# A change to a kernel

A Trainium2 kernel in raw Bass. Each change is traced through the code before it is run; then its result is given, and at the end why.

## The inputs

The reference program's inputs, by name, type and shape:

~~~text
L0_attn_x: float32 [8, 512, 128]
L0_attn_w_in: float32 [128, 128]
L0_attn_log_lambda: float32 [128]
L0_attn_w_out: float32 [128, 128]
L0_attn_D_skip: float32 [128]
L0_attn_ln1_g: float32 [128]
L0_attn_ln1_b: float32 [128]
L0_attn_ln2_g: float32 [128]
L0_attn_ln2_b: float32 [128]
L0_attn_w1: float32 [256, 128]
L0_attn_b1: float32 [256]
L0_attn_w2: float32 [128, 256]
L0_attn_b2: float32 [128]
L0_ffn_router_w: float32 [8, 128]
L0_ffn_w1: float32 [8, 256, 128]
L0_ffn_w2: float32 [8, 128, 256]
L1_attn_Wq: float32 [128, 128]
L1_attn_Wk: float32 [128, 128]
L1_attn_Wv: float32 [128, 128]
L1_attn_Wo: float32 [128, 128]
L1_ffn_gate_w: float32 [128, 8]
L1_ffn_bias: float32 [8]
L1_ffn_up_w: float32 [8, 128, 512]
L1_ffn_up_b: float32 [8, 512]
L1_ffn_down_w: float32 [8, 512, 128]
L1_ffn_down_b: float32 [8, 128]
L1_ffn_sw_up: float32 [128, 512]
L1_ffn_sb_up: float32 [512]
L1_ffn_sw_down: float32 [512, 128]
L1_ffn_sb_down: float32 [128]
~~~

## The kernel

This version passes the check below. Parts that the changes do not touch are left out, as marked.

~~~python
import concourse.bass as bass
from concourse import mybir
from contextlib import ExitStack
# ... lines 4 to 9 stand in the diff
P = 128
B, T = 8, 512
TB = T // P
NT = B * TB
E = 8
F0 = 2
# ... lines 16 to 21 stand in the diff
NEG = -1e30
BIG = 3e38
VEC = ['L0_attn_log_lambda', 'L0_attn_D_skip', 'L0_attn_ln1_g', 'L0_attn_ln1_b', 'L0_attn_ln2_g',
       'L0_attn_ln2_b', 'L0_attn_b1', 'L1_ffn_sb_up']
LAM, DSK, G1, B1V, G2, B2V, HB, SBU = 0, 1, 2, 3, 4, 5, 6, 8
# ... lines 27 to 29 left out
def hold(eng, sem, count):
    eng.wait_ge(sem, count)
    if not isinstance(count, int):
        eng.sem_inc(hold.pace[eng.engine])
def setup(nc, s, A, sem, sb):
# ... lines 35 to 37 left out
    uprow = sb("uprow", [E * F1, P])
    rtrow = sb("rtrow", [E, P])
    brow = sb("brow", [1, 2 * P + E])
    sel = sb("sel", [1, 3, P])
    one = sb("one", [1, P])
    lamc = sb("lamc", [P, 2])
    win = sb("win", [P, P])
    wq_t = sb("wq_t", [P, 2, P])
    x_in = s.x_in
    w_in = sem("w_in")
    cst, cst2, chain, lam_in, lam_r, win_r = (sem(n) for n in ("cst", "cst2", "chain_setup", "lam_in", "lam_r", "win_r"))
    turned, evac_a, evac_v = sem("turned"), sem("evac_a"), sem("evac_v")
# ... lines 50 to 55 left out
    jobs.append([(nat[:, k, :], P) for k in (4, 5, 8, 9)] + [s.m2T[:, :]])
    jobs.append([(nat[:, k, :], P) for k in (6, 7)] + [wq_t[:, :, :].rearrange("p k d -> p (k d)")])
    jobs.append([(win[:, :], P)] + [s.winT[:, :]])
# ... lines 59 to 70 stand in the diff
            sp.dma_start(nat[:, 1, :], A['L0_attn_w_out']).then_inc(w_in, 16)
            sp.dma_start(nat[:, 2:4, :], A['L0_attn_w1'].rearrange("(c p) d -> p c d", p=P)).then_inc(w_in, 16)
            sp.dma_start(nat[:, 4:6, :], A['L0_attn_w2'].rearrange("p (c d) -> p c d", c=2)).then_inc(w_in, 16)
            for k, name in enumerate(['L1_attn_Wq', 'L1_attn_Wk', 'L1_attn_Wv', 'L1_attn_Wo']):
                sp.dma_start(nat[:, 6 + k, :], A[name]).then_inc(w_in, 16)
            sp.dma_start(rtrow[:, :], A['L0_ffn_router_w']).then_inc(w_in, 16)
            sp.dma_start(brow[:, 0:P], A['L0_attn_b2'].rearrange("(a n) -> a n", a=1)).then_inc(w_in, 16)
            sp.dma_start(brow[:, 2 * P:2 * P + E], A['L1_ffn_bias'].rearrange("(a n) -> a n", a=1)).then_inc(w_in, 16)
# ... lines 79 to 85 stand in the diff
            sp.dma_start(stage[:, 2 * E:4 * E, :].rearrange("p (e c) f -> p e (c f)", e=E),
# ... lines 87 to 92 stand in the diff
            pool.memset(s.ident[:, :], 0.0).then_inc(cst, 1)
# ... lines 94 to 100 stand in the diff
            pool.affine_select(out=s.later[:, :], in_=s.later[:, :], compare_op=ALU.is_ge, fill=NEG, base=0,
                               pattern=[[-1, P]], channel_multiplier=1).then_inc(cst, 1)
            pool.affine_select(out=s.laterT[:, :], in_=s.laterT[:, :], compare_op=ALU.is_ge, fill=NEG, base=0,
                               pattern=[[1, P]], channel_multiplier=-1).then_inc(cst, 1)
            for e in range(E):
                pool.memset(s.rev[:, e:e + 1], float(E - e)).then_inc(cst, 1)
            pool.memset(s.eps1[:, :], EPS).then_inc(cst, 1)
            pool.memset(s.eps2[:, :], EPS * EPS).then_inc(cst, 1)
# ... lines 109 to 121 stand in the diff
            act.activation(lamc[:, 0:1], s.vec[:, LAM:LAM + 1], ACT.Sigmoid).then_inc(lam_in, 1)
            for g in range(0, len(jobs), 2):
                act.wait_ge(turned, 5 + g + 1)
                w = P * (len(jobs[g]) - 1)
                act.copy(jobs[g][-1], s.ps[:, (g % 4) * 512:(g % 4) * 512 + w]).then_inc(evac_a, 1)
        @block.vector
        def _(dve):
# ... lines 129 to 133 left out
            bank = lambda k, w: s.ps[:, k * 512:k * 512 + w]
# ... lines 135 to 157 left out
        def _(pe):
# ... lines 159 to 167 left out
            pe.matmul(at(7, P, 2 * P), one[:, :], one[:, :], start=True, stop=True).then_inc(turned, 1)
            for r in range(3):
                m = pe.matmul(at(4, 64 + r, 65 + r), sel[:, r, :], one[:, 0:1], start=True, stop=True)
            m.then_inc(turned, 1)
            for g, job in enumerate(jobs):
                if g >= 4:
                    pe.wait_ge(*((evac_a, (g - 4) // 2 + 1) if g % 2 == 0 else (evac_v, 5 + (g - 4) // 2 + 1)))
                if g == len(jobs) - 1:
                    pe.wait_ge(win_r, 1)
# ... lines 177 to 210 stand in the diff
    two = range(2)
    u0 = [sb(f"u0{k}", [P, TB, P]) for k in two]
    n1 = [sb(f"n1{k}", [P, TB, P]) for k in two]
# ... lines 214 to 219 left out
    mu = [sb(f"mu{k}", [P, TB]) for k in two]
# ... lines 221 to 225 left out
     h_turned, h_ready, hid_ready, hm_ready, mlp_ready, x_done, x1b_ready) = (sem(n) for n in names)
    chain = sem("chain_lru")
    psT = [s.ps[:, 512 * k:512 * k + 512] for k in (0, 1)]
    psU = [s.ps[:, 512 * k:512 * k + 512] for k in (2, 3)]
    psX = [s.ps[:, 512 * k:512 * k + 512] for k in (4, 5)]
    flat = lambda t: t[:, :, :].rearrange("p j d -> p (j d)")
    KCH = 12
    with nc.Block() as block:
        @block.vector
        def _(dve):
            with dve.Fori(0, B // 2) as i:
                n = [0]
                def link(ins):
                    n[0] += 1
                    ins.then_inc(chain, 1)
                def settle():
                    hold(dve, chain, KCH * i + n[0])
                for k in two:
                    tiles = bass.ds(2 * TB * i + TB * k, TB)
# ... lines 245 to 277 left out
                for k in two:
# ... lines 279 to 282 left out
                    xs = s.X[:, bass.ds(2 * TB * i + TB * k, TB), :]
# ... lines 284 to 287 left out
        def _(pool):
            with pool.Fori(0, B // 2) as i:
                for k in two:
                    hold(pool, n2_ready, 2 * i + (k + 1))
                    pool.tensor_tensor(x1[k][:, :, :], x1[k][:, :, :], s.b2row[:, :, :], ALU.add).then_inc(x1b_ready, 1)
        @block.scalar
        def _(act):
# ... lines 295 to 312 left out
        def _(pe):
# ... lines 314 to 346 left out
def normalise(dve, s, nb, mu, r, i, chain, count):
    tiles = bass.ds(TB * i, TB)
    dve.tensor_copy(mu[:, :], s.mv[:, tiles, 0])
    dve.tensor_copy(r[:, :], s.rstd[:, tiles])
    dve.tensor_copy(nb[:, :, :], s.X[:, tiles, :]).then_inc(chain, 1)
    hold(dve, chain, count)
    for j in range(TB):
# ... lines 354 to 374 stand in the diff
                    hold(dve, logit_ready, b + 1)
                    dve.tensor_copy(s.L[:, bass.ds(TB * b, TB), :], psL[k]).then_inc(logit_read, 1)
            dve.wait_ge(logit_read, B)
            n = [B]
            def link(ins):
                n[0] += 1
                ins.then_inc(chain, 1)
                dve.wait_ge(chain, n[0])
            wide = [P, NT, E]
            rev = s.rev[:, :].unsqueeze(1).broadcast_to(wide)
            bc = lambda t: t.unsqueeze(2).broadcast_to(wide)
# ... lines 386 to 388 left out
            for top, hot in ((s.top[:, 0, :], s.hot[:, 0, :, :]), (s.top[:, 1, :], s.hot[:, 1, :, :])):
                link(dve.tensor_reduce(top, s.L[:, :, :], AX.X, ALU.max))
                link(dve.tensor_tensor(hot, s.L[:, :, :], bc(top), ALU.is_equal))
                link(dve.tensor_tensor(hot, hot, rev, ALU.mult))
# ... lines 393 to 398 stand in the diff
                link(dve.tensor_scalar(s.gt[:, :], s.top[:, 1, :], 1.0, None, ALU.add))
                link(dve.reciprocal(s.top[:, 0, :], s.gt[:, :]))
                link(dve.tensor_tensor(s.top[:, 1, :], s.top[:, 1, :], s.top[:, 0, :], ALU.mult))
            else:
                dve.nop().then_inc(exp_in, 1)
                dve.wait_ge(exp_ready, 1)
                link(dve.tensor_tensor(s.gt[:, :], s.top[:, 0, :], s.top[:, 1, :], ALU.add))
# ... lines 406 to 439 stand in the diff
                    m.then_inc(turned, 1)
                for k in two:
                    pe.wait_ge(xs_ready, 2 * i + (k + 1))
# ... lines 443 to 574 stand in the diff
             "mc_ready", "mt_ps", "q2_ready", "st_ready", "p_ready", "pv_ready", "o_ready", "ot_ps", "a_ready",
             "at_ps", "af_ready", "wo_ps", "x_done", "misc_free")
    q = {n: sem(n + "t") for n in names}
    chain = sem("chain_t")
    zeroed = sem("zeroed")
# ... lines 580 to 588 left out
    bank = lambda k: s.ps[:, 512 * k:512 * k + 512]
# ... lines 590 to 594 left out
    def place(u):
        heads, tiles = units[u]
# ... lines 597 to 608 left out
    with nc.Block() as block:
        @block.sync
        def _(sp):
            sp.wait_ge(zeroed, 4)
            with sp.Fori(0, B) as b:
                hold(sp, q["q_ready"], NPJ * b + NPJ)
                for g in range(HG):
                    sp.dma_start(KZ[SLAB * g:SLAB * g + SLAB, g:H:HG, :].bitcast(F32),
                                 Kd[SLAB * g:SLAB * g + SLAB, :, :].bitcast(F32))\
                      .then_inc(q["kz_in"], 16)
                hold(sp, q["kz_in"], 16 * HG * b + 16 * HG)
        @block.vector
        def _(dve):
            dve.sem_inc(q["s_read"], 2)
            dve.wait_ge(zeroed, 4)
            NL = 2 + 2 * G
            with dve.Fori(0, B) as b:
                n = [0]
                def link(ins):
                    n[0] += 1
                    ins.then_inc(chain, 1)
                    hold(dve, chain, NL * b + n[0])
                tiles = bass.ds(TB * b, TB)
# ... lines 632 to 671 left out
                def outputs(gg):
                    hold(dve, q["pv_ready"], G * b + (gg + 1))
                    dve.tensor_copy(OT[:, :], PV).then_inc(q["o_ready"], 1)
                    hold(dve, q["ot_ps"], G * b + (gg + 1))
                    v = MISC.rearrange("p (t g c) -> p t g c", t=TB, g=HG)
                    link(dve.reciprocal(s.rd[:, :, :], v[:, :, :, DH]))
                    dst = AT[:, :, HG * DH * gg:HG * DH * gg + HG * DH].rearrange("p t (g d) -> p t g d", d=DH)
                    dve.tensor_tensor(dst, v[:, :, :, 0:DH], s.rd[:, :, :].unsqueeze(3).broadcast_to([P, TB, HG, DH]), ALU.mult)\
                       .then_inc(q["a_ready"], 1)
# ... lines 681 to 718 left out
        def _(pool):
            pool.memset(KZ[:, :, :].bitcast(F32), 0.0).then_inc(zeroed, 1)
            pool.memset(Vz[:, :, :, :], 0.0).then_inc(zeroed, 1)
            pool.memset(Mc[:, :, :], 0.0).then_inc(zeroed, 1)
            pool.wait_ge(zeroed, 3)
            pool.memset(Vz[:, :, :, DH:DH + 1], 1.0).then_inc(zeroed, 1)
        @block.tensor
        def _(pe):
            with pe.Fori(0, B) as b:
# ... lines 728 to 770 left out
                def values(gg):
# ... lines 772 to 774 left out
                    for kt in range(TB):
                        for g in range(HG):
                            c, col = where[g, kt]
# ... lines 778 to 780 left out
                def turn(gg):
                    pe.wait_ge(q["o_ready"], G * b + (gg + 1))
                    if gg + 1 < G:
                        pe.wait_ge(q["q2_ready"], G * b + (gg + 2))
                    for t in range(TB):
                        w = pe.transpose(MISC[:, t * P:t * P + P], OT[:, t * P:t * P + P], s.ident[:, :])
                    w.then_inc(q["ot_ps"], 1)
# ... lines 788 to 817 left out
def build(nc, A, out):
    with ExitStack() as ctx:
        def allocator(stack):
            return lambda name, shape, dt=F32: stack.enter_context(nc.sbuf_tensor(name, shape, dt))
        def sem(name):
            return ctx.enter_context(nc.semaphore(name))
        sb = allocator(ctx)
        hold.pace = {e.engine: sem(f"pace_{n}") for n, e in
                     (("dve", nc.vector), ("act", nc.scalar), ("pool", nc.gpsimd), ("sp", nc.sync))}
        def phase(fn, *args, buffers=True):
            with ExitStack() as own:
                fn(nc, s, *args, sem, *([allocator(own)] if buffers else []))
        s = Shared()
        s.ps = ctx.enter_context(nc.psum_tensor("ps", [P, 8 * 512], F32))
        s.X = sb("X", [P, NT, P])
        s.x_in = (s.X[:, :, :], ctx.enter_context(nc.semaphore("x_in")))
        s.ident, s.identb = sb("ident", [P, P]), sb("identb", [P, P], BF16)
        s.later, s.laterT = sb("later", [P, P], BF16), sb("laterT", [P, P], BF16)
        s.rev, s.eps1, s.eps2 = sb("rev", [P, E]), sb("eps1", [P, 1]), sb("eps2", [P, 1])
        s.junk = sb("junk", [P, 1])
# ... lines 838 to 843 stand in the diff
        s.swup, s.swdn = sb("swup", [P, F1 * P]), sb("swdn", [P, F1, P])
        s.st, s.mvt, s.mv = sb("st", [P, TB, 6]), sb("mvt", [P, TB, 2]), sb("mv", [P, NT, 2])
        s.std, s.std2, s.rstd, s.rr = (sb(n, [P, NT]) for n in ("std", "std2", "rstd", "rr"))
        s.mu, s.r = [sb(f"muc{k}", [P, TB]) for k in range(2)], [sb(f"rc{k}", [P, TB]) for k in range(2)]
        s.rd = sb("rd", [P, TB, HG])
        s.nb, s.xs = [sb(f"nb{k}", [P, TB, P]) for k in range(2)], [sb(f"xs{k}", [P, T]) for k in range(2)]
        s.b2row = s.bcast[:, 0:P].unsqueeze(1).broadcast_to([P, TB, P])
# ... lines 851 to 864 stand in the diff
            with ExitStack() as own:
                setup(nc, s, A, sem, allocator(own))
# ... lines 867 to 869 left out
            ffn(0)
        phase(stats_c, buffers=False)
# ... lines 872 to 899 stand in the diff
    import numpy as _np
    import concourse.bacc as _bacc
# ... lines 902 to 905 left out
    for name in _INS:
        a = _np.ascontiguousarray(inputs[name])
        arrays[f"in_{name}_dram"] = a
        args[name] = nc.dram_tensor(f"in_{name}_dram", a.shape, _mybir.dt.from_np(a.dtype), kind="ExternalInput").ap()
# ... lines 910 to 913 left out
~~~

## The check

Each version is built for the chip and then run in the instruction-level simulator with its race detector on. The run must end, and the outputs must be finite and agree with the reference within bounds. A version can fail by a data race, a semaphore race, a deadlock, NaN or inf, wrong values, a read of memory that it has not written, or a refusal by the build. The simulator fills memory that was never written with NaN and refuses most reads of bytes that still belong to an earlier tile. The race detector takes semaphore waits and drains, with what follows from them, as order. Queue order serves between TensorE's matmuls and transposes, except in the row-tile case below; on another engine it does not order a compute instruction's write after an earlier compute instruction's read, whatever the distance. It also counts as data races, when nothing orders them, two engines on one PSUM bank and 32-partition quadrant, reads included; two matmuls from different row tiles of one tiling mode into one bank and quadrant; and two Pool instructions in which different Q7 cores both read or both write the same 16 partitions, the cores being counted from each operand's start partition. A wait on an engine's compute instruction covers its earlier compute instructions. Most reads of SBUF or PSUM bytes last written under another tensor's name are refused, padding included.

## Change 1, to the kernel above

~~~diff
--- before.py
+++ after.py
@@ -4,6 +4,7 @@
 F32 = mybir.dt.float32
 F32R = mybir.dt.float32r
 BF16 = mybir.dt.bfloat16
+I32 = mybir.dt.int32
 ALU = mybir.AluOpType
 ACT = mybir.ActivationFunctionType
 AX = mybir.AxisListType
@@ -16,6 +17,9 @@
 F1 = 4
 H, DH = 16, 8
 HG = 4
+NG = 2
+GT = NT // NG
+GS = -(-(2 * GT + E - 1) // 8) * 8
 G = H // HG
 SLAB = P // HG
 EPS = 1e-5
@@ -59,12 +63,10 @@
     with nc.Block() as block:
         @block.sync
         def _(sp):
-            n = 0
             for k, name in enumerate(VEC):
                 r = [0, 1, 2, 3, 4, 5, 6, 8][k]
                 a = A[name].rearrange("(c p) -> c p", p=P)
                 sp.dma_start(vrow[r:r + a.shape[0], :], a).then_inc(w_in, 16)
-                n += 1
             sp.dma_start(x_in[0], A['L0_attn_x'].rearrange("b (j p) d -> p (b j) d", p=P)).then_inc(x_in[1], 16)
             sp.dma_start(uprow[:, :], A['L1_ffn_up_b'].rearrange("e (c p) -> (e c) p", p=P)).then_inc(w_in, 16)
             sp.dma_start(nat[:, 0, :], A['L0_attn_w_in']).then_inc(w_in, 16)
@@ -79,7 +81,6 @@
             sp.dma_start(s.down9[0:E, :], A['L1_ffn_down_b']).then_inc(w_in, 16)
             sp.dma_start(s.down9[E:E + 1, :], A['L1_ffn_sb_down'].rearrange("(a n) -> a n", a=1)).then_inc(w_in, 16)
             sp.dma_start(s.gateW[:, :], A['L1_ffn_gate_w']).then_inc(w_in, 16)
-            n += 14
             sp.dma_start(s.swup[:, :], A['L1_ffn_sw_up']).then_inc(w_in, 16)
             sp.dma_start(s.swdn[:, :, :], A['L1_ffn_sw_down'].rearrange("(c p) d -> p c d", p=P)).then_inc(w_in, 16)
             sp.dma_start(stage[:, 0:2 * E, :], A['L0_ffn_w1'].rearrange("e (c p) d -> p (e c) d", p=P)).then_inc(w_in, 16)
@@ -87,6 +88,10 @@
                          A['L0_ffn_w2'].rearrange("e p f -> p e f")).then_inc(w_in, 16)
             sp.dma_start(s.up[:, :, :], A['L1_ffn_up_w'].rearrange("e p f -> p e f")).then_inc(w_in, 16)
             sp.dma_start(s.down[:, :, :], A['L1_ffn_down_w'].rearrange("e (c p) d -> p (e c) d", p=P)).then_inc(w_in, 16)
+            sp.wait_ge(cst, 7)
+            for x in s.xslots:
+                sp.dma_start(x.rearrange("(n p) d -> p n d", p=P), s.zero[:, :].unsqueeze(1).broadcast_to([P, GS, P]))\
+                  .then_inc(s.zeroed, 16)
         loads = len(VEC) + 14 + 1 + 6
         @block.gpsimd
         def _(pool):
@@ -94,7 +99,16 @@
             pool.memset(s.identb[:, :], 0.0).then_inc(cst, 1)
             pool.memset(s.later[:, :], 0.0).then_inc(cst, 1)
             pool.memset(s.laterT[:, :], 0.0).then_inc(cst, 1)
-            pool.wait_ge(cst, 4)
+            pool.memset(s.before[:, :], 1.0).then_inc(cst, 1)
+            pool.memset(s.zero[:, :], 0.0).then_inc(cst, 1)
+            pool.memset(s.keep[:, :], 1.0).then_inc(cst, 1)
+            pool.wait_ge(cst, 7)
+            pool.affine_select(out=s.before[:, :], in_=s.before[:, :], compare_op=ALU.is_gt, fill=0.0, base=0,
+                               pattern=[[1, P]], channel_multiplier=-1).then_inc(cst, 1)
+            pool.memset(s.keep[:, 0:NG * E * GT:GT], 0.0).then_inc(cst, 1)
+            pool.memset(s.keep[:, NG * E * GT:NG * E * GT + NG * E:E], 0.0).then_inc(cst, 1)
+            pool.memset(s.onesb[:, :], 1.0).then_inc(cst, 1)
+            pool.iota(s.tileno[:, :], pattern=[[1, GS]], base=0, channel_multiplier=0, allow_small_or_imprecise_dtypes=True).then_inc(cst, 1)
             for m in (s.ident, s.identb):
                 pool.affine_select(out=m[:, :], in_=m[:, :], compare_op=ALU.not_equal, fill=1.0, base=0,
                                    pattern=[[-1, P]], channel_multiplier=1).then_inc(cst, 1)
@@ -109,13 +123,13 @@
             pool.memset(one[:, :], 1.0).then_inc(cst, 1)
             pool.memset(sel[:, :, :], 0.0).then_inc(cst, 1)
             pool.memset(s.qkT[:, :, :, :], 0.0).then_inc(cst, 1)
-            pool.wait_ge(cst, 8 + E + 5)
+            pool.wait_ge(cst, 16 + E + 5)
             selv = sel[:, :, :].rearrange("p r (g c) -> p r g c", g=HG)
             pool.memset(selv[:, 0, :, DH:2 * DH], -1.0).then_inc(cst2, 1)
             pool.memset(selv[:, 1, :, 2 * DH:3 * DH], -1.0).then_inc(cst2, 1)
             pool.memset(selv[:, 1, :, 3 * DH:3 * DH + 2], 1.0).then_inc(cst2, 1)
             pool.memset(selv[:, 2, :, 3 * DH:3 * DH + 2], 1.0).then_inc(cst2, 1)
-        NC1 = 8 + E + 5
+        NC1 = 16 + E + 5
         @block.scalar
         def _(act):
             act.wait_ge(evac_v, 2)
@@ -177,34 +191,35 @@
                 for k, (src, rows) in enumerate(job[:-1]):
                     m = pe.transpose(at(g % 4, k * P, k * P + P), src, s.ident[:, :])
                 m.then_inc(turned, 1)
-def token_stats(nc, s, sem, tag):
-    st_ready, mv_ready, std_ready, done = (sem(n + tag) for n in ("st", "mv", "std", "rs"))
+def token_stats(nc, s, k):
+    st_ready, mv_ready, std_ready, done = s.stats_sems
+    stds = k + (k > 0)
     with nc.Block() as block:
         @block.vector
         def _(dve):
-            if tag == "a":
+            if k == 0:
                 dve.wait_ge(s.x_in[1], 16)
             with dve.Fori(0, B) as i:
                 for j in range(TB):
                     m = dve.bn_stats(s.st[:, j, :], s.X[:, bass.ds(TB * i + j, 1), :])
                 m.then_inc(st_ready, 1)
-                hold(dve, st_ready, i + 1)
+                hold(dve, st_ready, i + (B * k + 1))
                 for j in range(TB):
                     m = dve.bn_aggr(s.mvt[:, j, :], s.st[:, j, :])
                 m.then_inc(mv_ready, 1)
-                hold(dve, mv_ready, 2 * i + 1)
+                hold(dve, mv_ready, 2 * i + (2 * B * k + 1))
                 dve.tensor_copy(s.mv[:, bass.ds(TB * i, TB), :], s.mvt[:, :, :]).then_inc(mv_ready, 1)
-            dve.wait_ge(std_ready, 1)
+            dve.wait_ge(std_ready, stds + 1)
             dve.reciprocal(s.rstd[:, :], s.std[:, :]).then_inc(done, 1)
-            if tag == "a":
+            if k == 0:
                 dve.wait_ge(std_ready, 2)
                 dve.reciprocal(s.rr[:, :], s.std2[:, :]).then_inc(done, 1)
-            dve.wait_ge(done, 1 + (tag == "a"))
+            dve.wait_ge(done, stds + 1 + (k == 0))
         @block.scalar
         def _(act):
-            act.wait_ge(mv_ready, 2 * B)
+            act.wait_ge(mv_ready, 2 * B * (k + 1))
             act.activation(s.std[:, :], s.mv[:, :, 1], ACT.Sqrt, bias=s.eps1[:, :]).then_inc(std_ready, 1)
-            if tag == "a":
+            if k == 0:
                 act.activation(s.std2[:, :], s.mv[:, :, 1], ACT.Sqrt, bias=s.eps2[:, :], scale=1.0 + EPS)\
                    .then_inc(std_ready, 1)
 def lru_block(nc, s, sem, sb):
@@ -354,21 +369,24 @@
         m = dve.tensor_scalar(nb[:, j, :], nb[:, j, :], mu[:, j:j + 1], r[:, j:j + 1], ALU.subtract, ALU.mult)
     return m
 def route(nc, s, sem, layer):
-    tag = '_' + str(layer)
-    (nb_ready, turned, xs_ready, logit_ready, logit_read, xf_done, chain, exp_in, exp_ready, gates) = (
-        sem(n + tag) for n in ("nb_ready", "turned", "xs_ready", "logit_ready", "logit_read", "xf_done", "chain",
-                               "exp_in", "exp_ready", "gates"))
+    tag = "_" + str(layer)
+    (nb_ready, turned, xs_ready, xn_ready, logit_ready, logit_read, xf_done, chain, exp_in, exp_ready, mb_ready,
+     rank_ps) = (
+        sem(n + tag) for n in ("nb_ready", "turned", "xs_ready", "xn_ready", "logit_ready", "logit_read", "xf_done",
+                               "chain", "exp_in", "exp_ready", "mb_ready", "rank_ps"))
     nb, xs = s.nb, s.xs
     W = s.rT if layer == 0 else s.gateW
     two = range(2)
     psT = [s.ps[:, 512 * k:512 * k + 512] for k in two]
     psL = [s.ps[:, 512 * (2 + k):512 * (2 + k) + TB * E].rearrange("p (j e) -> p j e", e=E) for k in two]
+    psR, psC = s.ps[:, 4 * 512:4 * 512 + NT * E], s.ps[:, 5 * 512:5 * 512 + NT * E]
     with nc.Block() as block:
         @block.vector
         def _(dve):
             with dve.Fori(0, B // 2) as i:
                 for k in two:
                     b = 2 * i + k
+                    hold(dve, xn_ready, b + 1)
                     normalise(dve, s, nb[k], s.mu[k], s.r[k], b, chain, b + 1).then_inc(nb_ready, 1)
                 for k in two:
                     b = 2 * i + k
@@ -393,6 +411,9 @@
                 link(dve.tensor_reduce(s.gt[:, :], hot, AX.X, ALU.max))
                 link(dve.tensor_tensor(hot, hot, bc(s.gt[:, :]), ALU.is_equal))
                 link(dve.scalar_tensor_tensor(s.L[:, :, :], hot, -BIG, s.L[:, :, :], ALU.mult, ALU.add))
+            by_group = lambda t: t.rearrange("p (g j) e -> p g j e", g=NG)
+            Mb = s.Mb[:, :, :, :].rearrange("p g e j -> p g j e")
+            dve.tensor_tensor(Mb, by_group(s.hot[:, 0, :, :]), by_group(s.hot[:, 1, :, :]), ALU.add).then_inc(mb_ready, 1)
             if layer == 0:
                 dve.tensor_tensor(s.top[:, 1, :], s.top[:, 1, :], s.top[:, 0, :], ALU.subtract).then_inc(exp_in, 1)
                 dve.wait_ge(exp_ready, 1)
@@ -406,34 +427,66 @@
                 link(dve.tensor_scalar(s.gt[:, :], s.gt[:, :], 1e-6, None, ALU.add))
                 link(dve.reciprocal(s.gt[:, :], s.gt[:, :]))
                 link(dve.tensor_tensor(s.top[:, :, :], s.top[:, :, :], s.gt[:, :].unsqueeze(1).broadcast_to([P, 2, NT]), ALU.mult))
+                for k in two:
+                    link(dve.tensor_tensor(s.wg[:, k, :, :], s.hot[:, k, :, :], bc(s.top[:, k, :]), ALU.mult))
+                dve.wait_ge(xf_done, B + 2)
+                link(dve.tensor_tensor(s.gate9[:, :, 0:E], s.wg[:, 0, :, :], s.wg[:, 1, :, :], ALU.add))
+            dve.wait_ge(rank_ps, 1)
+            GE = NG * E
+            C = s.C[:, :, :]
+            flatC = C.rearrange("p a j -> p (a j)")
+            link(dve.tensor_tensor_scan(flatC, s.keep[:, 0:GE * GT], psC, 0.0, ALU.mult, ALU.add))
+            link(dve.tensor_copy(s.tot[:, :], C[:, :, GT - 1]))
+            link(dve.tensor_tensor(flatC, flatC, psC, ALU.subtract))
+            link(dve.tensor_tensor(flatC, flatC, psR, ALU.add))
+            link(dve.tensor_scalar(s.toti[:, :], s.tot[:, :], float(P - 1), None, ALU.add))
+            link(dve.tensor_scalar(s.toti[:, :], s.toti[:, :], 7, None, ALU.arith_shift_right))
+            link(dve.tensor_copy(s.tot[:, :], s.toti[:, :]))
+            link(dve.tensor_tensor_scan(s.ends[:, :], s.keep[:, GE * GT:GE * GT + GE], s.tot[:, :], 0.0, ALU.mult, ALU.add))
+            link(dve.tensor_tensor(s.tot[:, :], s.ends[:, :], s.tot[:, :], ALU.subtract))
+            link(dve.tensor_scalar(s.tot[:, :], s.tot[:, :], float(P), None, ALU.mult))
+            link(dve.tensor_tensor(C, C, s.tot[:, :].unsqueeze(2).broadcast_to([P, GE, GT]), ALU.add))
+            pos = C.rearrange("p (g e) j -> p g j e", g=NG)
             for k in two:
-                link(dve.tensor_tensor(s.hot[:, k, :, :], s.hot[:, k, :, :], bc(s.top[:, k, :]), ALU.mult))
-            dve.wait_ge(xf_done, B + 2)
-            link(dve.tensor_tensor(s.gate9[:, :, 0:E], s.hot[:, 0, :, :], s.hot[:, 1, :, :], ALU.add))
+                hot = by_group(s.hot[:, k, :, :])
+                link(dve.tensor_tensor(hot, hot, pos, ALU.mult))
+                link(dve.tensor_reduce(s.gt[:, :], s.hot[:, k, :, :], AX.X, ALU.add))
+                link(dve.tensor_copy(s.slot[:, k, :], s.gt[:, :]))
+            for g in range(NG):
+                cmp = s.cmp[0:1, :, :]
+                link(dve.tensor_tensor(cmp, s.tileno[0:1, :].unsqueeze(2).broadcast_to([1, GS, E]),
+                                       s.ends[0:1, E * g:E * g + E].unsqueeze(1).broadcast_to([1, GS, E]), ALU.is_ge))
+                link(dve.tensor_reduce(s.tef[0:1, GS * g:GS * g + GS], cmp, AX.X, ALU.add))
+            link(dve.tensor_scalar(s.te[0:1, :], s.tef[0:1, :], float(E - 1), None, ALU.min))
         @block.scalar
         def _(act):
+            act.sem_inc(xn_ready, 2)
             with act.Fori(0, B // 2) as i:
                 for k in two:
-                    hold(act, turned, 2 * i + (k + 1))
+                    b = 2 * i + k
+                    hold(act, nb_ready, b + 1)
+                    act.activation(s.XN[:, bass.ds(TB * b, TB), :], nb[k][:, :, :], ACT.Identity).then_inc(xn_ready, 1)
+                    hold(act, turned, b + 1)
                     act.activation(xs[k][:, :], psT[k], ACT.Identity).then_inc(xs_ready, 1)
             act.wait_ge(exp_in, 1)
-            act.activation(s.top[:, 0:2, :] if layer else s.top[:, 1, :], s.top[:, 0:2, :] if layer else s.top[:, 1, :],
-                           ACT.Sigmoid if layer else ACT.Exp).then_inc(exp_ready, 1)
+            top = s.top[:, 0:2, :] if layer else s.top[:, 1, :]
+            act.activation(top, top, ACT.Sigmoid if layer else ACT.Exp).then_inc(exp_ready, 1)
         @block.gpsimd
         def _(pool):
             pool.sem_inc(xf_done, 2)
-            pool.memset(s.gate9[:, :, :], 1.0)
-            with pool.Fori(0, B // 2) as i:
-                for k in two:
-                    hold(pool, xs_ready, 2 * i + (k + 1))
-                    pool.tensor_copy(s.xf[:, bass.ds(T * (2 * i + k), T)], xs[k][:, :]).then_inc(xf_done, 1)
-            pool.wait_ge(xf_done, B + 2)
+            if layer == 1:
+                pool.memset(s.gate9[:, :, :], 1.0)
+                with pool.Fori(0, B // 2) as i:
+                    for k in two:
+                        hold(pool, xs_ready, 2 * i + (k + 1))
+                        pool.tensor_copy(s.xf[:, bass.ds(T * (2 * i + k), T)], xs[k][:, :]).then_inc(xf_done, 1)
+                pool.wait_ge(xf_done, B + 2)
         @block.tensor
         def _(pe):
             with pe.Fori(0, B // 2) as i:
                 for k in two:
                     pe.wait_ge(nb_ready, 2 * i + (k + 1))
-                    if k == 0:
+                    if k == 0 and layer == 1:
                         pe.wait_ge(xf_done, 2 * i + 2)
                     for j in range(TB):
                         m = pe.transpose(psT[k][:, j * P:j * P + P], nb[k][:, j, :], s.ident[:, :])
@@ -443,132 +496,237 @@
                     for j in range(TB):
                         m = pe.matmul(psL[k][:, j, :], xs[k][:, j * P:j * P + P], W[:, :], start=True, stop=True)
                     m.then_inc(logit_ready, 1)
-def experts(nc, s, sem, layer):
+            pe.wait_ge(mb_ready, 1)
+            Mb = s.Mb[:, :, :, :].rearrange("p g e j -> p (g e j)")
+            pe.matmul(psR, s.before[:, :], Mb, start=True, stop=True)
+            pe.matmul(psC, s.onesb[:, :], Mb, start=True, stop=True).then_inc(rank_ps, 1)
+def experts(nc, s, sem, layer, out=None):
     tag = "x" + str(layer)
-    (hid_ready, gelu_done, y_ready, y_read, chain, gt_in, gt_ready, gT_ready) = (
-        sem(n + tag) for n in ("hid_ready", "gelu_done", "y_ready", "y_read", "chain", "gt_in", "gt_ready", "gT_ready"))
+    def sems(name, count):
+        return [sem(f"{name}{k}{tag}") for k in range(count)]
+    BT = 2 * TB
+    GB = GS // BT
+    BODIES = NG * GB
+    GD = GT // TB
     two = range(2)
+    scattered, x_load, w_load, stored, gathered = (sems("scattered", NG), sems("x_load", 2), sems("w_load", BT),
+                                                   sems("stored", 2), sems("gathered", GD))
+    (x_turned, xT_ready, hid_ready, gelu_done, y_ready, yb_ready, combined, chain) = (
+        sem(n + tag) for n in ("x_turned", "xT_ready", "hid_ready", "gelu_done", "y_ready", "yb_ready", "combined", "chain"))
+    if layer == 1:
+        gb_ready, gT_ps, gT_ready, sh_ready, sg_done, sy_ready, sy_read, x_done, x_out = (
+            sem(n + tag) for n in ("gb_ready", "gT_ps", "gT_ready", "sh_ready", "sg_done", "sy_ready", "sy_read", "x_done", "x_out"))
     NC = F0 if layer == 0 else F1
-    NE = E + layer
-    hb = s.hb
     bank = lambda k: s.ps[:, 512 * k:512 * k + 512]
-    psY = [bank(4), bank(5)]
-    psG, psB = s.ps[0:E + 1, 512 * 6:512 * 7], bank(7)
-    def up(e, c):
-        if layer == 0:
-            return s.w1T[:, e, c * P:c * P + P]
-        return s.up[:, e, c * P:c * P + P] if e < E else s.swup[:, c * P:c * P + P]
-    def down(e, c):
-        if layer == 0:
-            return s.w2T[:, e * F0 + c, :]
-        return s.down[:, e * F1 + c, :] if e < E else s.swdn[:, c, :]
-    NP = NC // 2
+    psT, psY, psH = [bank(0), bank(1)], [bank(2), bank(3)], [bank(4), bank(5)]
+    psG, psS = s.ps[0:E + 1, 512 * 6:512 * 7], bank(7)
+    W1 = s.w1T if layer == 0 else s.up
+    W2 = s.w2T if layer == 0 else s.down
+    xrows = [x.rearrange("(n p) d -> p n d", p=P) for x in s.xslots]
+    yrows = [y.rearrange("(n p) d -> p n d", p=P) for y in s.yslots]
+    xt, xT, wst, hb, yb, YG = s.xt, s.xT, s.wst, s.hb, s.yb, s.YG
+    flat = lambda t: t.rearrange("p j d -> p (j d)")
+    def expert(eng, i, t):
+        return eng.value_load(s.te[0:1, bass.ds(BT * i + t, 1)], min_val=0, max_val=E - 1)
     with nc.Block() as block:
-        @block.tensor
-        def _(pe):
-            pe.sem_inc(y_ready, 1)
-            with pe.Fori(0, B) as b:
-                x = s.xf[:, bass.ds(T * b, T)]
-                if layer == 1:
-                    pe.wait_ge(gt_in, b + 1)
-                    for j in range(TB):
-                        m = pe.transpose(psG[:, j * P:j * P + P], s.gb[:, j, :], s.ident[:, :])
-                    m.then_inc(gt_ready, 1)
-                def second(e):
-                    pe.wait_ge(gelu_done, NE * NP * b + (NP * (e + 1) + 2))
-                    pe.wait_ge(y_read, NE * b + max(e + 1, 2))
-                    for j in range(TB):
-                        for c in range(NC):
-                            m = pe.matmul(psY[e % 2][:, j * P:j * P + P], hb[e % 2][:, c, j * P:j * P + P], down(e, c),
-                                          start=(c == 0), stop=(c == NC - 1))
-                    m.then_inc(y_ready, 1)
-                for e in range(NE):
-                    for q in range(NP):
-                        n = NP * e + q
-                        pe.wait_ge(gelu_done, NE * NP * b + (n + 1))
-                        for c in two:
-                            m = pe.matmul(bank(2 * (n % 2) + c), up(e, 2 * q + c), x, start=True, stop=True)
-                        m.then_inc(hid_ready, 1)
-                    if e >= 1:
-                        second(e - 1)
-                second(NE - 1)
-                if layer == 1:
-                    pe.wait_ge(gT_ready, b + 1)
-                    for j in range(TB):
-                        m = pe.matmul(psB[:, j * P:j * P + P], s.gT[:, j * P:j * P + P], s.down9[:, :], start=True, stop=True)
-                    m.then_inc(y_ready, 1)
+        @block.sync
+        def _(sp):
+            def loads(g, n):
+                i = n + g * GB
+                for r in two:
+                    hold(sp, x_turned, 2 * i + (r + 1))
+                    sp.dma_start(xt[r][:, :, :], xrows[g][:, bass.ds(BT * n + TB * r, TB), :]).then_inc(x_load[r], 16)
+                    for t in range(TB * r, TB * r + TB):
+                        hold(sp, hid_ready, BT * i + (t + 1))
+                        e = expert(sp, i, t)
+                        sp.dma_start(wst[t][:, :], W1[:, bass.ds(e, 1), :].rearrange("p e f -> p (e f)"))\
+                          .then_inc(w_load[t], 16)
+            def stores(g, n):
+                i = n + g * GB
+                for r in two:
+                    hold(sp, yb_ready, 2 * i + (r + 3))
+                    sp.dma_start(yrows[g][:, bass.ds(BT * n + TB * r, TB), :], yb[r][:, :, :]).then_inc(stored[r], 16)
+            for g in range(NG):
+                sp.wait_ge(scattered[g], 16 * 2 * GT)
+                loads(g, 0)
+                if g > 0:
+                    stores(g - 1, GB - 1)
+                with sp.Fori(0, GB - 1) as n:
+                    loads(g, n + 1)
+                    stores(g, n)
+            stores(NG - 1, GB - 1)
+            if layer == 1:
+                for b in range(B):
+                    sp.wait_ge(x_done, b + 1)
+                    sp.dma_start(out[b].rearrange("(j p) d -> p j d", p=P), s.X[:, TB * b:TB * b + TB, :]).then_inc(x_out, 16)
+                sp.wait_ge(x_out, 16 * B)
+            for r in two:
+                sp.wait_ge(stored[r], 16 * BODIES)
+        @block.gpsimd
+        def _(pool):
+            if layer == 0:
+                pool.wait_ge(s.zeroed, 16 * NG)
+            for j in range(NT):
+                for k in two:
+                    pool.indirect_dma_start(out=s.xslots[j // GT][:, :], out_offset=bass.IndirectOffsetOnAxis(ap=s.slot[:, k, j:j + 1], axis=0),
+                                            in_=s.XN[:, j, :], in_offset=None).then_inc(scattered[j // GT], 16)
+            for g in range(NG):
+                for r in two:
+                    pool.wait_ge(stored[r], 16 * GB * (g + 1))
+                for b in range(GD):
+                    if g > 0:
+                        pool.wait_ge(combined, GD * (g - 1) + b + 1)
+                    for j in range(TB):
+                        for k in two:
+                            pool.indirect_dma_start(out=YG[:, TB * b + j, k, :], out_offset=None, in_=s.yslots[g][:, :],
+                                                    in_offset=bass.IndirectOffsetOnAxis(
+                                                        ap=s.slot[:, k, GT * g + TB * b + j:GT * g + TB * b + j + 1], axis=0))\
+                                .then_inc(gathered[b], 16)
         @block.scalar
         def _(act):
             act.sem_inc(gelu_done, 2)
-            with act.Fori(0, B) as b:
-                for e in range(NE):
-                    for q in range(NP):
-                        n = NP * e + q
-                        hold(act, hid_ready, NE * NP * b + (n + 1))
-                        if q == 0:
-                            hold(act, y_ready, (NE + layer) * b + max(e, 1))
-                        if layer == 0:
-                            m = act.activation(hb[e % 2][:, 2 * q:2 * q + 2, :], s.ps[:, 1024 * (n % 2):1024 * (n % 2) + 1024],
-                                               ACT.Gelu)
-                        else:
-                            for c in two:
-                                col = e * F1 + 2 * q + c
-                                bias = s.upb[:, col:col + 1] if e < E else s.vec[:, SBU + 2 * q + c:SBU + 2 * q + c + 1]
-                                m = act.activation(hb[e % 2][:, 2 * q + c, :], bank(2 * (n % 2) + c), ACT.Gelu, bias=bias)
-                        m.then_inc(gelu_done, 1)
+            if layer == 1:
+                act.sem_inc(sg_done, 2)
+                with act.Fori(0, B) as b:
+                    for c in range(NC):
+                        hold(act, sh_ready, NC * b + (c + 1))
+                        if c == 0:
+                            hold(act, sy_ready, b + 1)
+                        act.activation(s.hs[:, c, :], psH[c % 2], ACT.Gelu, bias=s.vec[:, SBU + c:SBU + c + 1]).then_inc(sg_done, 1)
+            with act.Fori(0, BODIES) as i:
+                for t in range(BT):
+                    if layer == 1:
+                        e = expert(act, i, t)
+                    hold(act, hid_ready, BT * i + (t + 1 + BT))
+                    hold(act, y_ready, BT * i + (t + 1))
+                    if layer == 0:
+                        m = act.activation(hb[t % 2][:, 0:NC * P], psH[t % 2][:, 0:NC * P], ACT.Gelu)
+                    else:
+                        for c in range(NC):
+                            m = act.activation(hb[t % 2][:, c * P:c * P + P], psH[t % 2][:, c * P:c * P + P], ACT.Gelu,
+                                               bias=s.upb[:, bass.ds(e * NC + c, 1)])
+                    m.then_inc(gelu_done, 1)
         @block.vector
         def _(dve):
-            dve.sem_inc(y_read, 2)
-            NL = 7 if layer else 2
-            with dve.Fori(0, B) as b:
-                tiles = bass.ds(TB * b, TB)
-                n = [0]
-                def link(ins):
-                    n[0] += 1
-                    ins.then_inc(chain, 1)
-                def settle():
-                    hold(dve, chain, NL * b + n[0])
-                m = dve.tensor_copy(s.gb[:, :, :], s.gate9[:, tiles, :])
+            dve.sem_inc(yb_ready, 2)
+            if layer == 1:
+                with dve.Fori(0, B) as b:
+                    tiles = bass.ds(TB * b, TB)
+                    dve.tensor_copy(s.gb[:, :, :], s.gate9[:, tiles, :]).then_inc(gb_ready, 1)
+                    hold(dve, gT_ps, b + 1)
+                    dve.tensor_copy(s.gT[:, :], psG).then_inc(gT_ready, 1)
+                    hold(dve, sy_ready, b + 2)
+                    dve.tensor_copy(s.SH[:, tiles, :], psS.rearrange("p (j d) -> p j d", j=TB)).then_inc(sy_read, 1)
+            def turned(i, r):
+                hold(dve, x_turned, 2 * i + (r + 3))
+                dve.tensor_copy(xT[r][:, :], psT[r]).then_inc(xT_ready, 1)
+            def outputs(i, r):
+                hold(dve, y_ready, BT * i + (TB * r + TB + 2))
+                hold(dve, stored[r], 16 * i) if not isinstance(i, int) else (dve.wait_ge(stored[r], 16 * i) if i else None)
+                dve.tensor_copy(flat(yb[r][:, :, :]), psY[r]).then_inc(yb_ready, 1)
+            for r in two:
+                turned(0, r)
+            def body(i, more):
+                outputs(i, 0)
+                if more:
+                    turned(i + 1, 0)
+                    turned(i + 1, 1)
+                outputs(i, 1)
+            body(0, True)
+            with dve.Fori(1, BODIES - 1) as i:
+                body(i, True)
+            body(BODIES - 1, False)
+            n = [0]
+            def link(ins):
+                n[0] += 1
+                ins.then_inc(chain, 1)
+                dve.wait_ge(chain, n[0])
+            for b in range(B):
+                g, w = b // GD, b % GD
+                dve.wait_ge(gathered[w], 16 * 2 * TB * (g + 1))
+                rows = YG[:, TB * w:TB * w + TB, :, :]
+                gates = s.top[:, :, TB * b:TB * b + TB].rearrange("p k t -> p t k").unsqueeze(3).broadcast_to([P, TB, 2, P])
+                link(dve.tensor_tensor(rows, rows, gates, ALU.mult))
+                xs = s.X[:, TB * b:TB * b + TB, :]
+                acc = s.acc[:, :, :]
+                dve.tensor_tensor(acc, rows[:, :, 0, :], rows[:, :, 1, :], ALU.add).then_inc(combined, 1)
+                dve.wait_ge(combined, b + 1)
                 if layer == 1:
-                    m.then_inc(gt_in, 1)
-                    hold(dve, gt_ready, b + 1)
-                    dve.tensor_copy(s.gT[:, :], psG).then_inc(gT_ready, 1)
-                    hold(dve, gT_ready, b + 1)
+                    link(dve.tensor_tensor(acc, acc, s.SH[:, TB * b:TB * b + TB, :], ALU.add))
+                    link(dve.tensor_scalar(acc, acc, 0.1, None, ALU.mult))
+                    link(dve.tensor_reduce(s.mu[0][:, :], acc, AX.X, ALU.max, apply_absolute_value=True))
+                    link(dve.tensor_scalar(s.mu[0][:, :], s.mu[0][:, :], 1e-6, None, ALU.add))
+                    link(dve.reciprocal(s.mu[0][:, :], s.mu[0][:, :]))
+                    link(dve.tensor_tensor(acc, acc, s.mu[0][:, :].unsqueeze(2).broadcast_to([P, TB, P]), ALU.mult))
+                    dve.tensor_tensor(xs, xs, acc, ALU.add).then_inc(x_done, 1)
+                    dve.wait_ge(x_done, b + 1)
                 else:
-                    link(m)
-                    settle()
-                for e in range(NE):
-                    hold(dve, y_ready, (NE + layer) * b + (e + 2))
-                    if e >= 1:
-                        hold(dve, y_read, 2 + NE * b + e)
-                    for j in range(TB):
-                        if e == 0:
-                            m = dve.tensor_scalar(s.acc[:, j, :], psY[0][:, j * P:j * P + P], s.gb[:, j, e:e + 1], None, ALU.mult)
-                        else:
-                            m = dve.scalar_tensor_tensor(s.acc[:, j, :], psY[e % 2][:, j * P:j * P + P], s.gb[:, j, e:e + 1],
-                                                         s.acc[:, j, :], ALU.mult, ALU.add)
-                    m.then_inc(y_read, 1)
-                hold(dve, y_read, 2 + NE * b + NE)
-                acc = s.acc[:, :, :]
-                if layer == 1:
-                    hold(dve, y_ready, (NE + 1) * b + (NE + 2))
-                    link(dve.tensor_tensor(s.acc[:, :, :].rearrange("p j d -> p (j d)"), psB,
-                                           s.acc[:, :, :].rearrange("p j d -> p (j d)"), ALU.add))
-                    settle()
-                    link(dve.tensor_scalar(acc, acc, 0.1, None, ALU.mult))
-                    settle()
-                    link(dve.tensor_reduce(s.mu[0][:, :], acc, AX.X, ALU.max, apply_absolute_value=True))
-                    settle()
-                    link(dve.tensor_scalar(s.mu[0][:, :], s.mu[0][:, :], 1e-6, None, ALU.add))
-                    settle()
-                    link(dve.reciprocal(s.mu[0][:, :], s.mu[0][:, :]))
-                    settle()
-                    link(dve.tensor_tensor(acc, acc, s.mu[0][:, :].unsqueeze(2).broadcast_to([P, TB, P]), ALU.mult))
-                    settle()
-                xs = s.X[:, tiles, :]
-                link(dve.tensor_tensor(xs, xs, acc, ALU.add))
-                settle()
-                assert n[0] == NL, (n, NL)
+                    link(dve.tensor_tensor(xs, xs, acc, ALU.add))
+        @block.tensor
+        def _(pe):
+            pe.sem_inc(x_turned, 2)
+            pe.sem_inc(hid_ready, BT)
+            pe.sem_inc(y_ready, 2)
+            if layer == 1:
+                pe.sem_inc(sy_ready, 1)
+                with pe.Fori(0, B) as b:
+                    x = s.xf[:, bass.ds(T * b, T)]
+                    for c in range(NC):
+                        pe.wait_ge(sg_done, NC * b + (c + 1))
+                        pe.matmul(psH[c % 2], s.swup[:, c * P:c * P + P], x, start=True, stop=True).then_inc(sh_ready, 1)
+                    pe.wait_ge(gb_ready, b + 1)
+                    for j in range(TB):
+                        m = pe.transpose(psG[:, j * P:j * P + P], s.gb[:, j, :], s.ident[:, :])
+                    m.then_inc(gT_ps, 1)
+                    pe.wait_ge(gT_ready, b + 1)
+                    pe.wait_ge(sg_done, NC * b + (NC + 2))
+                    for j in range(TB):
+                        o = psS[:, j * P:j * P + P]
+                        for c in range(NC):
+                            pe.matmul(o, s.hs[:, c, j * P:j * P + P], s.swdn[:, c, :], start=(c == 0), stop=False)
+                        m = pe.matmul(o, s.gT[:, j * P:j * P + P], s.down9[:, :], start=False, stop=True)
+                    m.then_inc(sy_ready, 1)
+            def turn(i, r):
+                pe.wait_ge(x_load[r], 16 * i + 16)
+                for j in range(TB):
+                    m = pe.transpose(psT[r][:, j * P:j * P + P], xt[r][:, j, :], s.ident[:, :])
+                m.then_inc(x_turned, 1)
+            def first(i, t):
+                r = t // TB
+                pe.wait_ge(w_load[t], 16 * i + 16)
+                if t % TB == 0:
+                    pe.wait_ge(xT_ready, 2 * i + (r + 1))
+                pe.wait_ge(gelu_done, BT * i + (t + 1))
+                for c in range(NC):
+                    m = pe.matmul(psH[t % 2][:, c * P:c * P + P], wst[t][:, c * P:c * P + P],
+                                  xT[r][:, (t % TB) * P:(t % TB) * P + P], start=True, stop=True)
+                m.then_inc(hid_ready, 1)
+            def second(i, t):
+                r = t // TB
+                e = expert(pe, i, t)
+                pe.wait_ge(gelu_done, BT * i + (t + 3))
+                if t % TB == 0:
+                    pe.wait_ge(yb_ready, 2 * i + (r + 1))
+                for c in range(NC):
+                    m = pe.matmul(psY[r][:, (t % TB) * P:(t % TB) * P + P], hb[t % 2][:, c * P:c * P + P],
+                                  W2[:, bass.ds(e * NC + c, 1), :].rearrange("p e d -> p (e d)"),
+                                  start=(c == 0), stop=(c == NC - 1))
+                m.then_inc(y_ready, 1)
+            def body(i, more):
+                for t in range(BT):
+                    first(i, t)
+                    if t >= 1:
+                        second(i, t - 1)
+                    if t == TB and more:
+                        turn(i + 1, 0)
+                if more:
+                    turn(i + 1, 1)
+                second(i, BT - 1)
+            turn(0, 0)
+            turn(0, 1)
+            with pe.Fori(0, BODIES - 1) as i:
+                body(i, True)
+            body(BODIES - 1, False)
 def attention(nc, s, sem, sb):
     NCH = 5 * HG // 2
     names = ("nb_ready", "turned", "xs_ready", "q_ps", "qh_ready", "q_ready", "v_ps", "v_ready", "kz_in", "s_ready", "s_read",
@@ -838,6 +996,13 @@
         s.vec, s.upb, s.rT, s.gateW = sb("vec", [P, NVEC]), sb("upb", [P, E * F1]), sb("rT", [P, E]), sb("gateW", [P, E])
         s.bcast, s.sgn, s.lam = sb("bcast", [P, 2 * P + E]), sb("sgn", [P, 3]), sb("lam", [P, T])
         s.dskip, s.winT, s.m1T, s.m2T = sb("dskip", [P, P]), sb("winT", [P, P]), sb("m1T", [P, 3 * P]), sb("m2T", [P, 4 * P])
+        s.zero = sb("zero", [P, P])
+        s.before, s.onesb = sb("before", [P, P], BF16), sb("onesb", [P, P], BF16)
+        s.keep, s.tileno = sb("keep", [P, NG * E * GT + NG * E]), sb("tileno", [1, GS])
+        s.xslots, s.yslots = ([nc.dram_tensor(f"{n}slots{g}", (GS * P, P), F32, kind="Internal").ap() for g in range(NG)]
+                              for n in "xy")
+        s.zeroed = sem("slots_zeroed")
+        s.stats_sems = [sem(f"stats_{n}") for n in ("st", "mv", "std", "done")]
         s.qkT = sb("qkT", [P, 2, G, P])
         s.down9 = sb("down9", [E + 1, P])
         s.up, s.down = sb("up", [P, E, F1 * P]), sb("down", [P, E * F1, P])
@@ -851,14 +1016,30 @@
         def ffn(layer):
             with ExitStack() as own:
                 fs = allocator(own)
-                s.xf = fs(f"xf{layer}", [P, B * T])
+                s.XN = fs(f"XN{layer}", [P, NT, P])
+                if layer == 1:
+                    s.xf = fs("xf", [P, B * T])
+                    s.SH = fs("SH", [P, NT, P])
+                    s.hs = fs("hs", [P, F1, T])
+                    s.wg = fs("wg", [P, 2, NT, E])
                 s.L, s.hot = fs(f"L{layer}", [P, NT, E]), fs(f"hot{layer}", [P, 2, NT, E])
                 s.top, s.gt = fs(f"top{layer}", [P, 2, NT]), fs(f"gt{layer}", [P, NT])
                 s.gate9, s.gb = fs(f"gate9{layer}", [P, NT, E + 1]), fs(f"gb{layer}", [P, TB, E + 1])
                 s.gT, s.acc = fs(f"gT{layer}", [E + 1, T]), fs(f"acc{layer}", [P, TB, P])
-                s.hb = [fs(f"hb{layer}{k}", [P, F1, T]) for k in range(2)]
+                s.slot, s.te = fs(f"slot{layer}", [P, 2, NT], I32), fs(f"te{layer}", [1, NG * GS], I32)
+                s.tef, s.cmp = fs(f"tef{layer}", [1, NG * GS]), fs(f"cmp{layer}", [1, GS, E])
+                s.Mb = fs(f"Mb{layer}", [P, NG, E, GT], BF16)
+                s.C, s.tot, s.ends = fs(f"C{layer}", [P, NG * E, GT]), fs(f"tot{layer}", [P, NG * E]), fs(f"ends{layer}", [P, NG * E])
+                s.toti = fs(f"toti{layer}", [P, NG * E], I32)
+                NC = F1 if layer else F0
+                s.xt = [fs(f"xt{layer}{k}", [P, TB, P]) for k in range(2)]
+                s.xT = [fs(f"xT{layer}{k}", [P, T]) for k in range(2)]
+                s.wst = [fs(f"wst{layer}{k}", [P, NC * P]) for k in range(2 * TB)]
+                s.hb = [fs(f"hb{layer}{k}", [P, NC * P]) for k in range(2)]
+                s.yb = [fs(f"yb{layer}{k}", [P, TB, P]) for k in range(2)]
+                s.YG = fs(f"YG{layer}", [P, GT, 2, P])
                 phase(route_layer[layer], buffers=False)
-                phase(experts_layer[layer], buffers=False)
+                phase(experts_layer[layer], *([out] if layer else []), buffers=False)
         with ExitStack() as early:
             es = allocator(early)
             s.w1T, s.w2T = es("w1T", [P, E, F0 * P]), es("w2T", [P, E * F0, P])
@@ -872,28 +1053,22 @@
         phase(attention)
         phase(stats_d, buffers=False)
         ffn(1)
-        stored = sem("stored")
-        with nc.Block() as block:
-            @block.sync
-            def _(sp):
-                sp.dma_start(out.rearrange("b (j p) d -> p (b j) d", p=P), s.X[:, :, :]).then_inc(stored, 16)
-                sp.wait_ge(stored, 16)
 def stats_a(nc, s, sem):
-    token_stats(nc, s, sem, "a")
+    token_stats(nc, s, 0)
 def stats_b(nc, s, sem):
-    token_stats(nc, s, sem, "b")
+    token_stats(nc, s, 1)
 def stats_c(nc, s, sem):
-    token_stats(nc, s, sem, "c")
+    token_stats(nc, s, 2)
 def stats_d(nc, s, sem):
-    token_stats(nc, s, sem, "d")
+    token_stats(nc, s, 3)
 def route0(nc, s, sem):
     route(nc, s, sem, 0)
 def route1(nc, s, sem):
     route(nc, s, sem, 1)
 def experts0(nc, s, sem):
     experts(nc, s, sem, 0)
-def experts1(nc, s, sem):
-    experts(nc, s, sem, 1)
+def experts1(nc, s, out, sem):
+    experts(nc, s, sem, 1, out)
 route_layer, experts_layer = (route0, route1), (experts0, experts1)
 _INS = ['L0_attn_x', 'L0_attn_w_in', 'L0_attn_log_lambda', 'L0_attn_w_out', 'L0_attn_D_skip', 'L0_attn_ln1_g', 'L0_attn_ln1_b', 'L0_attn_ln2_g', 'L0_attn_ln2_b', 'L0_attn_w1', 'L0_attn_b1', 'L0_attn_w2', 'L0_attn_b2', 'L0_ffn_router_w', 'L0_ffn_w1', 'L0_ffn_w2', 'L1_attn_Wq', 'L1_attn_Wk', 'L1_attn_Wv', 'L1_attn_Wo', 'L1_ffn_gate_w', 'L1_ffn_bias', 'L1_ffn_up_w', 'L1_ffn_up_b', 'L1_ffn_down_w', 'L1_ffn_down_b', 'L1_ffn_sw_up', 'L1_ffn_sb_up', 'L1_ffn_sw_down', 'L1_ffn_sb_down']
 def kernel(**inputs):
~~~

### Trace

1. The diff, in order.
- Constants: NG=2, GT=16, GS=ceil(39/8)*8=40.
- setup: dead counter `n` dropped; two zero-fill DMAs to `xslots`; new memsets, an affine_select and an iota; `cst` totals raised by 8.
- token_stats: one set of four semaphores, offset by k.
- route: `XN` copy with `xn_ready`; `xf` and `gate9` for layer 1 only; `Mb`, rank matmuls in banks 4 and 5, slots and `te`.
- experts: rewritten as scatter, tiled matmuls with per-tile weights, gather, combine.
- build: new tensors, DRAM slots, final store moved into experts.

2. `cst`. Seven memsets precede `pool.wait_ge(cst, 7)`; five more instructions follow (affine_select, two `keep` memsets, onesb, iota). Before: 8+E+5. Added: 3+5=8, giving 16+E+5, as written. The strided `keep` memsets come after the wait, so their overwrite is ordered. `sp.wait_ge(cst, 7)` covers `s.zero`. Closed.

3. token_stats. `st_ready` gains 8 per call: call k=1 waits i+9. `mv_ready` gains 16. `std_ready` totals 2, 3, 4, 5; `stds` for k=0..3 is 0, 2, 3, 4, so the waits are 1 (then 2), 3, 4, 5. `done` ends 2, 3, 4, 5. All match.

4. Route buffers. `xn_ready` starts at 2; normalise for b=2 waits 3, which is the `XN` copy of b=0. In layer 0 the `xf_done` wait on PE is gone. Does something else keep psT? The transposes of i+1 wait `nb_ready`, raised after DVE met `logit_ready` of i, which follows `xs_ready`, the read of psT. Closed. In layer 1 the Pool copy still gates PE through `xf_done` 2i+2.

5. Ranks. `before[p,j]` is 1 where j-p>0, so psR counts earlier partitions and psC column totals; each is 256 fp32, 1 KiB, in its own bank. Both operands are bf16. The scan resets at `keep` indices 0,16,..,240, one per (g,e) row. C minus psC plus psR is the exclusive rank. Tiles are (tot+127)>>7 in int32; the second scan resets at 256 and 264. `hot` is overwritten by `hot*pos` only after `rank_ps`, itself after `mb_ready`, so the `Mb` read is ordered. Each scan and subtract has at most one PSUM input, as the Trainium skill demands of VectorE. Worst case is 32+7=39 tiles of 40. `te` counts ends not above tileno, clipped to 7.

6. Who writes the slots? `xslots` are zero-filled, and Pool waits `s.zeroed` 32 in layer 0. In layer 1 stale rows are finite. `yslots` rows are all stored, 5 bodies by 8 tiles per group = 40 tiles. `gate9` is unwritten in layer 0 but read only in layer 1. `XN` is written entirely in route. No unwritten read.

7. Scatter. 64 indirect DMAs; group 0's 32 raise `scattered[0]` to 512, and SP waits 16*2*16=512. Only the total is awaited, so DMAs sharing the semaphore do no harm. Slots are unique, since the rank is exclusive and one token's two experts differ. Are concurrent scatters into one DRAM tensor a race? The addresses are disjoint; a detector that took the whole `xslots` as written would object, and that cannot be settled from the code.

8. Loads, body i. x_load[r] i=0 needs `x_turned` 1 and 2 (preset 2); i=1, r=0 needs 3, after turn(0,0). Weight tile t, i=1, t=0 needs `hid_ready` 9 (preset 8), after first(0,0) has read wst[0]. One DMA per semaphore is in flight.

9. PE ring. first(i,t) waits `gelu_done` 8i+t+1 with 2 preset: the gelu two tiles back has read psH[t%2]. The gelu waits `y_ready` 8i+t+1, preset 2: the second two back has read hb. second(i,0) waits `yb_ready` 2i+1; for i=1 that is 3, outputs(0,0). outputs(i,1) waits 8i+10, second(i,7). turned(i+1,0) waits turn(i+1,0), issued after first(i,4), so xT[0]'s readers first(i,0..3) are covered. turn(i+1,1) follows first(i,7). All consistent.

10. Deadlock? SP issues loads(i+1) before stores(i). The last load needs first(i,7), which needs second(i,4), which needs outputs(i-1,1), which needs stores up to i-2. Those are already issued. At the group edge loads(5) precedes stores(4): the same shape. DVE's order outputs(i,0), turned(i+1,0), turned(i+1,1), outputs(i,1) meets PE's order second(3), turn 0, first(7), turn 1, second(7). No cycle.

11. `stored[r]`: DVE waits 16i before writing yb for body i, so one store is in flight, and Pool's 80 is met by exactly five. Gathers of group 1 into window b wait `combined` b+1; DVE waits 128 then 256 on `gathered[w]`. Closed.

12. Layer 1 shared part. psS has no explicit `sy_read` wait; PE's `gT_ready` b+2 comes from a DVE copy after the SH copy, so the read is covered. psH passes to the expert loop after `sg_done` 8*4+2. The K=9 matmul joins the K=128 group in bank 7 from the same PE queue and starts at row 0, so no different row tiles of one mode arise. DVE's and ACT's banks differ.

13. Operand question: `bias=s.upb[:, bass.ds(e * NC + c, 1)]` puts a register offset in a pointer operand. Elsewhere normalise copies `mu` and `r` to fixed buffers before using them as scalars. Is it illegal? The Trainium skill does not say; no printed line forbids it. It stays the open risk. The other register offsets sit on tensor operands, as `s.xf[:, bass.ds(...)]` already did.

14. Space at layer 1: the ffn buffers come to about 119 KiB and the persistent ones about 77, so near 196 of 208 KiB usable. It fits. Final store: `x_done` b+1 per batch, then `x_out` 128.

15. Weighing: every counter, bank and buffer reuse closes. The riskiest new access is the reuse of psT/xT across bodies, closed by `turn(i + 1, 0)` standing after first(i,4) and `turn(i + 1, 1)` after first(i,7). What remains is the register-offset bias and the treatment of overlapping scatters, neither shown to fail. A pass is forecast, with a build refusal as the main alternative.

Verdict before the run: it passes the check (chance of passing: 64 in 100).

### Result

The version passed the check.

## Why change 1 passed

A near version failed with a data race:

~~~text
RaceCondition: Single-core race (core 0)
WRITE(hm1) without proper synchronization with prior op READ(zero) that updates slots_zeroed to 16, but this WRITE only waited on slots_zeroed >= 0. The prior op is SDMA packets on HWDGE queue of SP (qSPDynamicHW) engines 0,1,2,3,4,5,6,7,8,9,10,11,12,13,14,15 (#30 on engine 0).
Prior Instruction I-83 :  SP DMACopy wait:S[cst]>=7 out=[dt.float32@xslots_set:[[128, 128], [16384, 80], [1, 128]]] in=[dt.float32@zero_set:[[128, 128], [0, 80], [1, 128]]] queue=qSPDynamicHW mode=Copy oob_is_err=True cce_op=AluOpType.bypass single_packet=False ant_dge_precooked=True  update:S[slots_zeroed]+=16
[cut]
~~~

From that version to this one (the hunks that bear on the fault; 5 others are left out):

~~~diff
--- before.py
+++ after.py
@@ -46,5 +46,4 @@
     one = sb("one", [1, P])
     lamc = sb("lamc", [P, 2])
-    zero = sb("zero", [P, P])
     win = sb("win", [P, P])
     wq_t = sb("wq_t", [P, 2, P])
@@ -91,6 +90,7 @@
             sp.dma_start(s.down[:, :, :], A['L1_ffn_down_w'].rearrange("e (c p) d -> p (e c) d", p=P)).then_inc(w_in, 16)
             sp.wait_ge(cst, 7)
-            sp.dma_start(s.xslots.rearrange("(n p) d -> p n d", p=P), zero[:, :].unsqueeze(1).broadcast_to([P, NG * GS, P]))\
-              .then_inc(s.zeroed, 16)
+            for x in s.xslots:
+                sp.dma_start(x.rearrange("(n p) d -> p n d", p=P), s.zero[:, :].unsqueeze(1).broadcast_to([P, GS, P]))\
+                  .then_inc(s.zeroed, 16)
         loads = len(VEC) + 14 + 1 + 6
         @block.gpsimd
@@ -101,5 +101,5 @@
             pool.memset(s.laterT[:, :], 0.0).then_inc(cst, 1)
             pool.memset(s.before[:, :], 1.0).then_inc(cst, 1)
-            pool.memset(zero[:, :], 0.0).then_inc(cst, 1)
+            pool.memset(s.zero[:, :], 0.0).then_inc(cst, 1)
             pool.memset(s.keep[:, :], 1.0).then_inc(cst, 1)
             pool.wait_ge(cst, 7)
@@ -566,8 +566,8 @@
         def _(pool):
             if layer == 0:
-                pool.wait_ge(s.zeroed, 16)
+                pool.wait_ge(s.zeroed, 16 * NG)
             for j in range(NT):
                 for k in two:
-                    pool.indirect_dma_start(out=s.xslots[:, :], out_offset=bass.IndirectOffsetOnAxis(ap=s.slot[:, k, j:j + 1], axis=0),
+                    pool.indirect_dma_start(out=s.xslots[j // GT][:, :], out_offset=bass.IndirectOffsetOnAxis(ap=s.slot[:, k, j:j + 1], axis=0),
                                             in_=s.XN[:, j, :], in_offset=None).then_inc(scattered[j // GT], 16)
             for g in range(NG):
@@ -997,8 +997,9 @@
         s.bcast, s.sgn, s.lam = sb("bcast", [P, 2 * P + E]), sb("sgn", [P, 3]), sb("lam", [P, T])
         s.dskip, s.winT, s.m1T, s.m2T = sb("dskip", [P, P]), sb("winT", [P, P]), sb("m1T", [P, 3 * P]), sb("m2T", [P, 4 * P])
+        s.zero = sb("zero", [P, P])
         s.before, s.onesb = sb("before", [P, P], BF16), sb("onesb", [P, P], BF16)
         s.keep, s.tileno = sb("keep", [P, NG * E * GT + NG * E]), sb("tileno", [1, GS])
-        s.xslots = nc.dram_tensor("xslots", (NG * GS * P, P), F32, kind="Internal").ap()
-        s.yslots = nc.dram_tensor("yslots", (NG * GS * P, P), F32, kind="Internal").ap()
+        s.xslots, s.yslots = ([nc.dram_tensor(f"{n}slots{g}", (GS * P, P), F32, kind="Internal").ap() for g in range(NG)]
+                              for n in "xy")
         s.zeroed = sem("slots_zeroed")
         s.stats_sems = [sem(f"stats_{n}") for n in ("st", "mv", "std", "done")]
~~~

The easiest place to break is the lifetime of the zero-fill's source. SP issues the `xslots` DMAs in setup after `sp.wait_ge(cst, 7)`. That wait orders the memset before the read; no printed line of setup waits for the read to end. The first printed wait on `s.zeroed` is Pool's `pool.wait_ge(s.zeroed, 16 * NG)` in layer 0's experts.

The near version took the source from setup's own allocator, `zero = sb("zero", [P, P])`. `with ExitStack() as own:` frees those bytes at setup's end. The message shows the result: a write to `hm1`, which "only waited on slots_zeroed >= 0", conflicts with the SP DMACopy that reads `zero_set`. `hm1` is likely an LRU buffer placed on the freed bytes; its allocation is in lines left out.

Here `s.zero = sb("zero", [P, P])` stands in `build`, on the outer stack, so no later tensor gets those bytes while the DMAs read. The destinations are safe too: two DMAs give 32, and Pool waits 16 * 2 = 32 before scattering.

The rule comes from the message: a write over bytes that a DMA still reads needs order after that read, such as a wait on that DMA's semaphore. The Trainium skill agrees that the full increment is what marks a DMA as finished. Splitting the slots into one tensor per group is not in this message.

The trace in hindsight. The forecast rested on steps 8 to 11, whose ring counts recompute: presets 2, 8 and 2, waits of 80 for five stores, 128 and 256 for gathers. The place where the near version broke was not tested: step 2 stops at "`sp.wait_ge(cst, 7)` covers `s.zero`", which orders only the memset, and no step asks how long the source must live. Step 14 counts persistent space without drawing that out. The pass settles two open doubts for build and simulator: step 7's scatters into one `xslots` tensor are not reported, and step 13's register-offset `bias` is accepted. Step 13 was a guess. What either does on a chip: not run.

To carry over. When a change starts a DMA in one phase and waits for it only in a later one, check that its SBUF source comes from an allocator that outlives the wait, as well as that the source was written before the DMA.
